# A change to a kernel

A Trainium2 kernel in Tile. Each change is traced through the code before it is run; then its result is given, and at the end why.

## The inputs

The reference program's inputs, by name, type and shape:

~~~text
x: float32 [64, 128, 256]
ctx_768: float32 [64, 128, 192]
L0_xattn_w_q: float32 [256, 1024]
L0_xattn_w_k: float32 [192, 1024]
L0_xattn_w_v: float32 [192, 1024]
L0_xattn_w_o: float32 [1024, 256]
L0_xattn_b_o: float32 [256]
L0_ffn_gate: float32 [256, 8]
L0_ffn_W1: float32 [8, 256, 512]
L0_ffn_b1: float32 [8, 512]
L0_ffn_W2: float32 [8, 512, 256]
L0_ffn_b2: float32 [8, 256]
~~~

## The kernel

This version passes the check below. Parts that the changes do not touch are left out, as marked.

~~~python
from contextlib import ExitStack
import concourse.bass as bass
import concourse.tile as tile
from concourse import mybir
from concourse.bass import ts
from concourse.masks import make_identity
from concourse._compat import with_exitstack
F32 = mybir.dt.float32
FR = mybir.dt.float32r
BF = mybir.dt.bfloat16
I32 = mybir.dt.int32
AF = mybir.ActivationFunctionType
ALU = mybir.AluOpType
AX = mybir.AxisListType
PSUM = bass.MemoryType.PSUM
TB = 384
class Side:
    PAUSE = "pause"
    def __init__(self, pieces):
        self.pieces, self.stage, self.waits, self.done = pieces, None, False, False
    def step(self):
        got = next(self.pieces, None)
        self.waits = got == self.PAUSE
        if got is None:
            self.done = True
        elif isinstance(got, str) and not self.waits:
            self.stage = got
        return got
    def spare(self):
        if self.done or self.stage is not None or self.waits:
            return 0
        got = self.step()
        return got if isinstance(got, float) else 0
    def finish(self):
        while not self.done and self.stage is None:
            self.step()
    def run(self, stage):
        self.finish()
        assert self.stage == stage, (self.stage, stage)
        self.stage = None
        self.step()
# ... lines 42 to 58 left out
):
    nc = tc.nc
    P = 128
    B, S, D = x.shape
    C = context.shape[2]
    INNER = w_q.shape[1]
    DH = 64
    E, _, H = W1.shape
    G = 4
    NG = B // G
    T = G * S
    ND = D // P
    CB = C - P
    NI = INNER // P
    NH = H // P
    SCALE = DH ** -0.5
    EPS = 1e-5
    NTOK = B * S
    AHEAD = T + TB
    REG = NTOK - T + AHEAD
    NB = (2 * NTOK + E * (TB - 1)) // TB
    NBU = 2 * NTOK // TB + E // 2
    NBA = 10
    NT = TB // P
    assert NB % 2 == NBU % 2 and AHEAD % P == 0
    RW = D + E + 1
    TOK = D + E
    keep = ctx.enter_context(tc.tile_pool(name="keep", bufs=1))
    slots = nc.dram_tensor("slots", (E * REG + TB, RW), F32, kind="Internal").ap()
    ident = keep.tile([P, P], F32, name="ident")
    make_identity(nc, ident)
    b1T = keep.tile([P, NH, E], F32, name="b1T")
    free = keep.tile([P, E], F32, name="free")
    for e in range(E):
        nc.gpsimd.memset(free[:, e : e + 1], float(e * REG))
    empty = keep.tile([P, NT, RW], F32, name="empty")
    nc.gpsimd.memset(empty, 0.0)
    def empties():
        emptyi = keep.tile([P, NT], I32, name="emptyi")
        nc.gpsimd.iota(emptyi, pattern=[[P, NT]], base=NTOK, channel_multiplier=1)
        nc.vector.tensor_copy(empty[:, :, TOK], emptyi)
        nc.sync.dma_start(out=slots[E * REG :].rearrange("(i p) d -> p i d", p=P), in_=empty)
        nc.sync.dma_start(out=out[NTOK:].rearrange("(i p) d -> p i d", p=P), in_=empty[:, :, 0:D])
    small = ctx.enter_context(tc.tile_pool(name="small", bufs=2))
    rows = ctx.enter_context(tc.tile_pool(name="rows", bufs=1))
    order = keep.tile([P, G, E], F32, name="order")
    for e in range(E):
        nc.gpsimd.memset(order[:, :, e : e + 1], float(E - e))
    ones = keep.tile([P, P], BF, name="ones")
    nc.vector.memset(ones, 1.0)
    tri = keep.tile([P, P], BF, name="tri")
    nc.gpsimd.affine_select(
        out=tri, in_=ones, pattern=[[1, P]], compare_op=ALU.is_gt, fill=0.0, base=0, channel_multiplier=-1
    )
    toki = rows.tile([P, NG * G], I32, tag="nT", name="toki")
    nc.gpsimd.iota(toki, pattern=[[P, NG * G]], base=0, channel_multiplier=1)
    tok = keep.tile([P, NG * G], F32, name="tok")
    nc.vector.tensor_copy(tok, toki)
    half = keep.tile([P, G], F32, name="half")
    nc.gpsimd.memset(half, -0.5)
    QP = P // 4
    wg = keep.tile([P, ND, QP], F32, name="wg")
    nc.gpsimd.memset(wg, 0.0)
    def layernorm(xs, dst, name):
        mv = small.tile([P, G, 2], F32, tag="mv", name=f"mv_{name}")
        st = small.tile([P, G, 6], F32, tag="st", name=f"st_{name}")
        for t in range(G):
            nc.vector.bn_stats(st[:, t], xs[:, t, :])
            yield 0.35
        for t in range(G):
            nc.vector.bn_aggr(mv[:, t, :], st[:, t])
        yield 0.4
        rs = small.tile([P, G], F32, tag="rs", name=f"rs_{name}")
        nc.vector.tensor_scalar(rs, mv[:, :, 1], EPS, None, ALU.add)
        nc.gpsimd.tensor_tensor(rs, rs, half, ALU.pow)
        yield Side.PAUSE
        for t in range(G):
            nc.vector.tensor_scalar(
                dst[:, t, 0:D], xs[:, t, :], mv[:, t, 0:1], rs[:, t : t + 1], ALU.subtract, ALU.mult
            )
            yield 0.35
    def flat(p):
        return p.rearrange("p t s -> p (t s)")
    scaled = []
    def best(g, n, score, hot):
        m = small.tile([P, G], F32, tag="m", name=f"m{n}_{g}")
        nc.vector.tensor_reduce(m, score, AX.X, ALU.max)
        yield 0.23
        key = small.tile([P, G, E], F32, tag="key", name=f"key{n}_{g}")
        nc.vector.tensor_tensor(key, score, m.unsqueeze(2).to_broadcast([P, G, E]), ALU.is_equal)
        yield 0.23
        nc.vector.tensor_tensor(key, key, order, ALU.mult)
        yield 0.23
        km = small.tile([P, G], F32, tag="km", name=f"km{n}_{g}")
# ... lines 153 to 156 left out
    def dispatch(g, xs):
        yield "out"
        nc.scalar.dma_start(
            out=out[g * T : (g + 1) * T].rearrange("(t p) d -> p t d", p=P), in_=xs
        )
        row = rows.tile([P, G, RW], F32, tag="row", name=f"row_{g}")
        yield from layernorm(xs, row, f"f{g}")
        nc.vector.tensor_copy(row[:, :, TOK], tok[:, ts(g, G)])
        yield "normalised"
        nT = rows.tile([P, ND, T], F32, tag="nT", name=f"nT_{g}")
        for c in range(ND):
            pt = ps_tr.tile([P, G, P], F32, tag="tr", name=f"np_{g}_{c}")
            for t in range(G):
                nc.tensor.transpose(pt[:, t, :], row[:, t, ts(c, P)], ident)
            (nc.scalar.copy if c == 0 else nc.vector.tensor_copy)(nT[:, c], flat(pt))
        yield "logits"
        pl = ps_mm.tile([P, T // 2], F32, tag="mm", name=f"pl_{g}")
        for h in range(2):
            for c in range(ND):
                nc.tensor.matmul(
                    pl[ts(2 * h + c, QP)], wg[:, c], nT[:, c, ts(h, T // 2)], start=True, stop=True
                )
        lg = nT[:, 0, 0 : T // 2]
        nc.scalar.copy(lg, pl)
        yield "turned"
        pg = ps_mm.tile([P, 2, P], F32, tag="mm", name=f"pg_{g}")
        for k in range(2):
            nc.tensor.transpose(pg[:, k], lg[:, ts(k, P)], ident)
        yield Side.PAUSE
        raw = small.tile([P, G, E], F32, tag="praw", name=f"praw_{g}")
        pgv = pg.rearrange("p k (h c e) -> p h k e c", h=2, c=ND)
        for h in range(2):
            nc.vector.tensor_reduce(raw[:, ts(h, 2)], pgv[:, h, :, 0:E], AX.X, ALU.add)
        yield 0.23
        m = small.tile([P, G], F32, tag="gm", name=f"gm_{g}")
        nc.vector.tensor_reduce(m, raw, AX.X, ALU.max)
        yield 0.23
        nc.vector.tensor_tensor(raw, raw, m.unsqueeze(2).to_broadcast([P, G, E]), ALU.subtract)
        yield "exp"
        nc.scalar.activation(raw, raw, AF.Exp)
        yield Side.PAUSE
        s = small.tile([P, G], F32, tag="gs", name=f"gs_{g}")
# ... lines 199 to 204 left out
        hot1 = small.tile([P, G, E], F32, tag="hot1", name=f"hot1_{g}")
        yield from best(g, 1, raw, hot1)
        rest = small.tile([P, G, E], F32, tag="rest", name=f"rest_{g}")
        nc.vector.scalar_tensor_tensor(rest, hot1, -2.0, raw, ALU.mult, ALU.add)
        yield 0.23
        hot2 = small.tile([P, G, E], F32, tag="hot2", name=f"hot2_{g}")
        yield from best(g, 2, rest, hot2)
        both = small.tile([P, G + 1, E], BF, tag="both", name=f"both_{g}")
# ... lines 213 to 215 left out
        pr = ps_mm.tile([P, G + 1, E], F32, tag="mm", name=f"pr_{g}")
        nc.tensor.matmul(pr, tri, both, start=True, stop=False)
# ... lines 218 to 221 left out
        slot = small.tile([P, G, E], F32, tag="slot", name=f"slot_{g}")
# ... lines 223 to 227 left out
        sel = small.tile([P, 2, G], F32, tag="sel", name=f"sel_{g}")
# ... lines 229 to 243 left out
        idx = small.tile([P, 2, G], I32, tag="idx", name=f"idx_{g}")
# ... lines 245 to 262 left out
    ps_mm = ctx.enter_context(tc.tile_pool(name="ps_mm", bufs=4, space=PSUM))
    ps_tr = ctx.enter_context(tc.tile_pool(name="ps_tr", bufs=2, space=PSUM))
    NK = -(-NTOK // TB)
    def numbered(meta, pattern, base, name):
        i = meta.tile([P] + [n for _, n in pattern], I32, tag=f"numbers{name[-1]}", name=f"{name}i")
        nc.gpsimd.iota(i, pattern=pattern, base=base, channel_multiplier=0)
        f = meta.tile([P] + [n for _, n in pattern], F32, name=name)
        nc.vector.tensor_copy(f, i)
        return f
    def schedule(meta, n, count, begin, name):
        blk = series["blk" + name]
        cum = meta.tile([P, E + 1], F32, name=f"cum{name}")
# ... lines 275 to 280 left out
        ge = meta.tile([P, n, E + 1], F32, name=f"ge{name}")
        nc.vector.tensor_tensor(ge, blk, cum.unsqueeze(1).to_broadcast([P, n, E + 1]), ALU.is_ge)
        yield 0.3
        hot = meta.tile([P, n, E], F32, name=f"hot{name}")
        nc.vector.tensor_tensor(hot, ge[:, :, 0:E], ge[:, :, 1:], ALU.subtract)
        shift = meta.tile([P, E], F32, name=f"shift{name}")
        nc.vector.scalar_tensor_tensor(shift, cum[:, 0:E], -float(TB), begin, ALU.mult, ALU.add)
        yield 0.3
        first = meta.tile([P, n, E], F32, name=f"first{name}")
# ... lines 290 to 295 left out
        nos = meta.tile([P, 2, n], F32, name=f"nos{name}")
# ... lines 297 to 302 left out
        nosi = meta.tile([P, 2, n], I32, name=f"nosi{name}")
        nc.vector.tensor_copy(nosi, nos)
        plan[name] = hot, nosi
    def prepare(meta, n, base, name):
        series["lim" + name] = numbered(meta, [[REG, E], [TB, NK]], base, f"lim{name}")
        series["blk" + name] = numbered(meta, [[1, n], [0, E + 1]], 0, f"blk{name}")
    def multiples(meta, op, name):
        lim = series["lim" + name]
        nc.vector.tensor_tensor(lim, lim, free.unsqueeze(2).to_broadcast([P, E, NK]), op)
        count = meta.tile([P, E], F32, name=f"count{name}")
        nc.vector.tensor_reduce(count, lim, AX.X, ALU.add)
        return count
    def full():
        plan["start"] = numbered(keep, [[REG, E]], 0, "startA")
        prepare(keep, NBA, TB, "A")
        yield Side.PAUSE
        count = multiples(keep, ALU.is_le, "A")
        yield Side.PAUSE
        yield from schedule(keep, NBA, count, plan["start"], "A")
    plan, series = {}, {}
    def prefill():
        freei = keep.tile([P, E], I32, name="freei")
        nc.vector.tensor_copy(freei, free)
        for e in range(E):
            r = nc.sync.value_load(freei[0:1, e : e + 1], min_val=e * REG, max_val=e * REG + NTOK - T)
            to = slots[bass.ds(r, AHEAD), :].rearrange("(i p) d -> p i d", p=P)
            for i in range(0, AHEAD // P, NT):
                n = min(NT, AHEAD // P - i)
                d = nc.sync.dma_start(out=to[:, i : i + n], in_=empty[:, 0:n])
                tc.add_to_no_dep_group("fill", d.ins)
                tc.declare_no_dep(d.ins, group="fill", reason="each expert has its own region, and each part its slots")
            yield
    def rest(meta):
        done = meta.tile([P, E], F32, name="done")
        nc.vector.tensor_reduce(done, plan["A"][0].rearrange("p n e -> p e n"), AX.X, ALU.add)
        count = multiples(meta, ALU.is_lt, "B")
        total = meta.tile([P, 1], F32, name="total")
        nc.vector.tensor_reduce(total, count, AX.X, ALU.add)
        plan["used"] = meta.tile([P, 1], I32, name="used")
        nc.vector.tensor_copy(plan["used"], total)
        nc.vector.tensor_tensor(count, count, done, ALU.subtract)
        begin = meta.tile([P, E], F32, name="begin")
        nc.vector.scalar_tensor_tensor(begin, done, float(TB), plan["start"], ALU.mult, ALU.add)
        for _ in schedule(meta, NB - NBA, count, begin, "B"):
            pass
    def of(b, what):
        hot, nosi = plan["A" if b < NBA else "B"]
        return (hot if what == "hot" else nosi), (b if b < NBA else b - NBA)
    behind = []
    def numbers(b):
        nosi, k = of(b, "nosi")
        r = nc.sync.value_load(nosi[0:1, 0, k : k + 1], min_val=0, max_val=E * REG)
        e = nc.sync.value_load(nosi[0:1, 1, k : k + 1], min_val=0, max_val=E - 1)
        return r, e
    def fetch(b):
        with tc.issue_after(behind[-1]) if behind else ExitStack():
            r, e = numbers(b)
        w1 = wpool.tile([P, ND, H], F32, tag="w1", name=f"w1_{b}")
# ... lines 361 to 364 left out
        xb = bpool.tile([P, NT, RW], F32, tag="xb", name=f"xb_{b}")
# ... lines 366 to 371 left out
    def fetch_second(b, e):
        w2 = wpool.tile([P, NH, D], F32, tag="w2", name=f"w2_{b}")
        nc.sync.dma_start(
            out=w2,
            in_=W2[bass.ds(e, 1)].rearrange("o (c p) d -> p (o c) d", p=P),
        )
        bb = wpool.tile([P, D], F32, tag="bb", name=f"bb_{b}", bufs=3)
        nc.sync.dma_start(out=bb, in_=b2[bass.ds(e, 1)].rearrange("o d -> (o d)").partition_broadcast(P))
        return w2, bb
    def split(hi, lo, src):
        nc.scalar.copy(hi, src)
        nc.vector.tensor_tensor(lo, src, hi.bitcast(F32), ALU.subtract)
    def prepare_first(b, xb, w1):
        x_hi = bpool.tile([P, ND, TB], FR, tag="x_hi", name=f"bx_hi_{b}")
        x_lo = bpool.tile([P, ND, TB], FR, tag="x_lo", name=f"bx_lo_{b}")
        w_hi = wpool.tile([P, ND, H], FR, tag="w1_hi", name=f"w1_hi_{b}")
        w_lo = wpool.tile([P, ND, H], FR, tag="w1_lo", name=f"w1_lo_{b}")
        bias = bpool.tile([P, NH], F32, tag="bias", name=f"bias_{b}")
        gt = bpool.tile([P, NT], F32, tag="gt", bufs=4, name=f"gt_{b}")
        tk = bpool.tile([P, NT], I32, tag="tk", bufs=4, name=f"tk_{b}")
        def parts():
            for c in range(ND):
                pt = ps_tr.tile([P, TB], F32, tag="tr", name=f"bxp_{b}_{c}")
# ... lines 395 to 398 left out
                if c == 0:
                    hot, k = of(b, "hot")
                    bs = bpool.tile([P, NH, E], F32, tag="bs", name=f"bs_{b}")
# ... lines 402 to 405 left out
                if c == 1:
                    hot, k = of(b, "hot")
                    gs = bpool.tile([P, NT, E], F32, tag="gs", name=f"gs_{b}")
# ... lines 409 to 415 left out
    def prepare_second(b, w2):
        w_hi = wpool.tile([P, NH, D], FR, tag="w2_hi", name=f"w2_hi_{b}")
        w_lo = wpool.tile([P, NH, D], FR, tag="w2_lo", name=f"w2_lo_{b}")
        def parts():
            for c in range(ND):
                half = ts(c, NH // ND)
                split(w_hi[:, half], w_lo[:, half], w2[:, half])
                yield
        return (w_hi, w_lo), parts()
    def first_layer(b, n, x_hi, x_lo, w_hi, w_lo, bias):
        ph = ps_mm.tile([P, TB], F32, tag="mm", name=f"ph_{b}_{n}")
# ... lines 427 to 432 left out
        h = hp.tile([P, TB], F32, tag="h", name=f"h_{b}_{n}")
        nc.scalar.activation(h, ph, AF.Relu, bias=bias[:, n : n + 1])
        h_hi = hp.tile([P, TB], FR, tag=f"h_hi{n}", name=f"h_hi_{b}_{n}")
        nc.scalar.activation(h_hi, ph, AF.Relu, bias=bias[:, n : n + 1])
        h_lo = hp.tile([P, TB], FR, tag=f"h_lo{n}", name=f"h_lo_{b}_{n}")
        nc.vector.tensor_tensor(h_lo, h, h_hi.bitcast(F32), ALU.subtract)
        return h_hi, h_lo
    def second_layer(b, t, hs, bb, w_hi, w_lo, gt, tk):
        y = bpool.tile([P, D], F32, tag="y", name=f"y_{b}_{t}", bufs=3)
        pool, tag = (ps_y, "y") if t < 2 else (ps_mm, "mm")
        py = pool.tile([P, D], F32, tag=tag, name=f"py_{b}_{t}")
# ... lines 444 to 460 left out
        tc.declare_no_dep(d.ins, group=f"combine{b}", reason="an expert has a token once")
    def experts(begin, end):
# ... lines 463 to 465 left out
        first, gated, parts = prepare_first(begin, *got[begin][:2])
        yield
        for _ in parts:
            yield
        pend = None
        for b in range(begin, end):
# ... lines 472 to 478 left out
            for n in range(NH):
                hs.append(first_layer(b, n, *first))
                next(parts if n < ND else parts2, None)
                if pend is not None and n > 0:
                    second_layer(pend[0], n - 1, *pend[1:])
                yield
# ... lines 485 to 490 left out
    with ExitStack() as ctx1:
        const = ctx1.enter_context(tc.tile_pool(name="const", bufs=1))
        xpool = ctx1.enter_context(tc.tile_pool(name="xpool", bufs=2))
        one = ctx1.enter_context(tc.tile_pool(name="one", bufs=1))
        two = ctx1.enter_context(tc.tile_pool(name="two", bufs=2))
        early = ctx1.enter_context(ExitStack())
        inputs = early.enter_context(tc.tile_pool(name="inputs", bufs=1, side="right"))
        inputs2 = early.enter_context(tc.tile_pool(name="inputs2", bufs=2, side="right"))
        ps_sc = early.enter_context(tc.tile_pool(name="ps_sc", bufs=1, space=PSUM))
        AB = 2
        def load_x(g):
            xs = xpool.tile([P, G, D], F32, tag="x", name=f"x_{g}")
            nc.sync.dma_start(out=xs, in_=x[g * G : (g + 1) * G].rearrange("b p d -> p b d"))
            return xs
        def load_context(g):
            cs = inputs.tile([P, G, 2 * P], F32, tag="ctx", name=f"ctx_{g}")
            src = context[g * G : (g + 1) * G].rearrange("b p d -> p b d")
            nc.sync.dma_start(out=cs[:, :, 0:C], in_=src)
            nc.sync.dma_start(out=cs[:, :, C : C + CB], in_=src[:, :, P:C])
            return cs
        def halves(dst_hi, dst_lo, src, scale=1.0):
            nc.scalar.mul(dst_hi, src, scale)
            nc.vector.scalar_tensor_tensor(dst_lo, src, scale, dst_hi.bitcast(F32), ALU.mult, ALU.subtract)
        def weights(n, parts, scale=1.0):
            hi = inputs.tile([P, 2, INNER], FR, name=f"w{n}_hi")
            lo = inputs.tile([P, 2, INNER], FR, name=f"w{n}_lo")
            def columns():
                for k in range(2):
                    cols = ts(k, INNER // 2)
                    raw = two.tile([P, 2, INNER // 2], F32, tag="at", bufs=AB, name=f"w{n}_{k}")
                    for r, c, src in parts:
                        nc.sync.dma_start(out=raw[r, c], in_=src[:, cols])
                    yield
                    halves(hi[:, :, cols], lo[:, :, cols], raw, scale)
                    yield
            return (hi, lo), columns()
        def query_weights():
            return weights("q", [(slice(0, P), c, w_q[ts(c, P)]) for c in range(ND)], SCALE)
        def context_weights(n, w):
            lower, upper = slice(0, CB), slice(CB, P)
            return weights(n, [(slice(0, P), 0, w[0:P]), (lower, 1, w[P:C]), (upper, 1, w[P:C])])
        def output_weights():
            hi = const.tile([P, NI, D], FR, name="wo_hi")
            lo = const.tile([P, NI, D], FR, name="wo_lo")
            wov = w_o.rearrange("(c p) n -> p c n", p=P)
            for c in range(2):
                raw = two.tile([P, NI // 2, D], F32, tag="at", bufs=AB, name=f"wo_{c}")
                nc.sync.dma_start(out=raw, in_=wov[:, ts(c, NI // 2)])
                halves(hi[:, ts(c, NI // 2)], lo[:, ts(c, NI // 2)], raw)
            return hi, lo
        def first_bias():
            b1r = const.tile([E * NH, P], F32, name="b1r")
            nc.sync.dma_start(out=b1r, in_=b1.rearrange("e (c p) -> (e c) p", p=P))
            b1p = ps_mm.tile([P, E, NH], F32, tag="mm", name="b1p")
            nc.tensor.transpose(b1p.rearrange("p e n -> p (e n)"), b1r, ident[: E * NH, : E * NH])
            nc.vector.tensor_copy(b1T, b1p.rearrange("p e n -> p n e"))
        turned = []
        def context_side(g):
            cs = cin.pop(g)
            pt = ps_tr.tile([P, G, P], F32, tag="tr", name=f"cap_{g}")
            for t in range(G):
                nc.tensor.transpose(pt[:, t, :], cs[:, t, 0:P], ident)
            a_hi = inputs2.tile([P, T], FR, tag="ca_hi", name=f"ca_hi_{g}")
            nc.scalar.copy(a_hi, flat(pt))
            a_lo = inputs2.tile([P, T], FR, tag="ca_lo", name=f"ca_lo_{g}")
            nc.vector.tensor_tensor(a_lo, flat(pt), a_hi.bitcast(F32), ALU.subtract)
            pt = ps_tr.tile([P, G, P], F32, tag="tr", name=f"cbp_{g}")
            for t in range(G):
                nc.tensor.transpose(pt[:, t, :], cs[:, t, P : 2 * P], ident)
            b = inputs2.tile([P, T], FR, tag="cb", name=f"cb_{g}")
            turned.append(nc.scalar.copy(b, flat(pt)).ins)
            nc.vector.tensor_tensor(b[CB:P], flat(pt)[CB:P], b.bitcast(F32)[CB:P], ALU.subtract)
            return a_hi, a_lo, b
        def normalised(g):
            xn = inputs.tile([P, G, D], F32, tag="xn", name=f"xn_{g}")
            return xn, Side(layernorm(xin[g], xn, f"a{g}"))
        def add_bias(g):
            with tc.issue_after(scaled[-1]):
                nc.gpsimd.tensor_tensor(xin[g], xin[g], bo.unsqueeze(1).to_broadcast([P, G, D]), ALU.add)
        def query_side(g, xn):
            hi = inputs.tile([P, ND, T], FR, tag="x_hi", name=f"x_hi_{g}")
            lo = inputs.tile([P, ND, T], FR, tag="x_lo", name=f"x_lo_{g}")
            def parts():
                for c in range(ND):
                    pt = ps_tr.tile([P, G, P], F32, tag="tr", name=f"xp_{g}_{c}")
                    for t in range(G):
                        nc.tensor.transpose(pt[:, t, :], xn[:, t, ts(c, P)], ident)
                    turned.append(nc.scalar.copy(hi[:, c], flat(pt)).ins)
                    nc.vector.tensor_tensor(lo[:, c], flat(pt), hi[:, c].bitcast(F32), ALU.subtract)
                    yield
            return (hi, lo), parts()
        def context_terms(c, w, cols_c, cols_w):
            a_hi, a_lo, b = c
            hi, lo = w
            return [
                (a_hi[:, cols_c], hi[:, 0, cols_w]),
                (a_lo[:, cols_c], hi[:, 0, cols_w]),
                (a_hi[:, cols_c], lo[:, 0, cols_w]),
                (b[:, cols_c], hi[:, 1, cols_w]),
                (b[0:CB, cols_c], lo[0:CB, 1, cols_w]),
            ]
        def values(g, n, t, c):
            u = n * G + t
            v = one.tile([P, 512], F32, tag=f"v{n}{t}", name=f"v_{g}_{n}_{t}")
            pv = ps_mm.tile([P, 512], F32, tag="mm", name=f"pv_{g}_{u}")
            terms = context_terms(c, wv, ts(t, P), ts(n, 512))
            for k, (a, w) in enumerate(terms):
                nc.tensor.matmul(pv, a, w, start=(k == 0), stop=(k == len(terms) - 1))
            if t%2==1:
                nc.vector.tensor_copy(v, pv)
            else:
                nc.scalar.copy(v, pv)
            vs[n, t] = v
        def project_queries(g, i, xT):
            hi, lo = xT
            pq = ps_mm.tile([P, T], F32, tag="mm", name=f"pq_{g}_{i}")
            terms = []
            for k in range(ND):
                terms += [
                    (wq_hi[:, k, ts(i, P)], hi[:, k]),
                    (wq_hi[:, k, ts(i, P)], lo[:, k]),
                    (wq_lo[:, k, ts(i, P)], hi[:, k]),
                ]
            for k, (w, a) in enumerate(terms):
                nc.tensor.matmul(pq, w, a, start=(k == 0), stop=(k == len(terms) - 1))
            q = inputs2.tile([P, 2, T], FR, tag="q", bufs=QB, name=f"q_{g}_{i}")
            nc.scalar.copy(q[:, 0], pq)
            nc.vector.tensor_tensor(q[:, 1], pq, q.bitcast(F32)[:, 0], ALU.subtract)
            qs = []
            for h in range(2):
                qs.append(inputs2.tile([P, T], FR, tag=f"qs{h}", bufs=SB, name=f"qs_{g}_{i}_{h}"))
                for u in range(2):
                    nc.sync.dma_start(out=qs[h].bitcast(F32)[ts(u, DH)], in_=q.bitcast(F32)[ts(h, DH), u])
            return qs
        def project_keys(g, i, c):
            pk = ps_mm.tile([P, T], F32, tag="mm", name=f"pk_{g}_{i}")
            terms = context_terms(c, wk, slice(0, T), ts(i, P))
            for k, (a, w) in enumerate(terms):
                nc.tensor.matmul(pk, w, a, start=(k == 0), stop=(k == len(terms) - 1))
            pkt = pk.rearrange("p (t k) -> p t k", k=S)
            k = inputs2.tile([P, G, 2, S], FR, tag="k", bufs=QB, name=f"k_{g}_{i}")
            nc.scalar.copy(k[:, :, 0], pkt)
            nc.vector.tensor_tensor(k[:, :, 1], pkt, k.bitcast(F32)[:, :, 0], ALU.subtract)
            ks = []
            for h in range(2):
                ks.append(inputs2.tile([P, G, 2, S], FR, tag=f"ks{h}", bufs=SB + 1, name=f"ks_{g}_{i}_{h}"))
                for u in range(2):
                    nc.sync.dma_start(out=ks[h].bitcast(F32)[ts(u, DH)], in_=k.bitcast(F32)[ts(h, DH)])
            return ks
        def scores(g, i, h, qs, ks):
            if h == 0:
                at[g * NI + i] = two.tile([P, 2, G, S], F32, tag="at", bufs=AB, name=f"at_{g}_{i}")
                sums[g * NI + i] = small.tile([P, 2, G], F32, tag="sm", name=f"sm_{g}_{i}")
            a = at[g * NI + i][:, h]
            sc = ps_sc.tile([P, G, 2, S], F32, tag="sc", name=f"sc_{g}_{i}_{h}")
            for t in range(G):
                nc.tensor.matmul(
                    sc[:, t].rearrange("p u k -> p (u k)"),
                    qs[h][:, ts(t, P)],
                    ks[h][:, t].rearrange("p u k -> p (u k)"),
                    start=True,
                    stop=True,
                )
            nc.scalar.copy(a, sc[:, :, 1])
            mx = small.tile([P, G], F32, tag="mx", name=f"mx_{g}_{i}_{h}")
            nc.vector.tensor_tensor(a, sc[:, :, 0], a, ALU.add)
            nc.vector.tensor_reduce(mx, a, AX.X, ALU.max, negate=True)
            return mx
        def weights_of(g, i, h, mx):
            a, sm = at[g * NI + i], sums[g * NI + i]
            for t in range(G):
                nc.scalar.activation(
                    a[:, h, t], a[:, h, t], AF.Exp, bias=mx[:, t : t + 1], accum_out=sm[:, h, t : t + 1]
                )
        def scale(g, i, h):
            a, sm = at[g * NI + i], sums[g * NI + i]
            rc = small.tile([P, G], F32, tag="rc", name=f"rc_{g}_{i}_{h}")
            nc.vector.reciprocal(rc, sm[:, h])
            d = nc.gpsimd.tensor_tensor(a[:, h], a[:, h], rc.unsqueeze(2).to_broadcast([P, G, S]), ALU.mult)
            scaled.append(d.ins)
        def turn(g, i, at):
            aT = []
            for h in range(2):
                pt = ps_tr.tile([P, G, S], F32, tag="tr", name=f"atp_{g}_{i}_{h}")
                for t in range(G):
                    nc.tensor.transpose(pt[:, t, :], at[:, h, t], ident)
                a = two.tile([P, G, S], F32, tag="aT", name=f"aT_{g}_{i}_{h}")
                turned.append(nc.scalar.copy(a, pt).ins)
                aT.append(a)
            return aT
        def mix(g, i, aT):
            col = i * P % 512
            po = ps_mm.tile([P, T], F32, tag="mm", name=f"av_{g}_{i}")
            for t in range(G):
                for h in range(2):
                    nc.tensor.matmul(
                        po[ts(h, DH), ts(t, P)],
                        vs[i * P // 512, t][:, col + h * DH : col + (h + 1) * DH],
                        aT[h][:, t, :],
                        start=True,
                        stop=True,
                    )
            hi = one.tile([P, T], FR, tag=f"o_hi{i % NO}", name=f"o_hi_{g}_{i}")
            nc.scalar.copy(hi, po)
            lo = one.tile([P, T], FR, tag=f"o_lo{i % NO}", name=f"o_lo_{g}_{i}")
            nc.vector.tensor_tensor(lo, po, hi.bitcast(F32), ALU.subtract)
            return hi, lo
        outputs = {}
        NO = 2
        def project(g, t, oT):
            po, first = outputs.get((g, t), (None, 0))
            for i in range(first, len(oT)):
                if i % NO == 0:
                    po = ps_mm.tile([P, D], F32, tag="mm", name=f"po_{g}_{t}_{i}")
                hi, lo = oT[i]
                terms = [(hi, wo_hi), (hi, wo_lo), (lo, wo_hi)]
                for k, (a, w) in enumerate(terms):
                    nc.tensor.matmul(
                        po, a[:, ts(t, P)], w[:, i], start=(i % NO + k == 0), stop=(i % NO == NO - 1 and k == 2)
                    )
                if i % NO == NO - 1:
                    nc.vector.tensor_tensor(xin[g][:, t, :], po, xin[g][:, t, :], ALU.add)
            outputs[g, t] = po, len(oT)
        NJ = NG * NI
        cT, xT, vs, qk, keys, at, sums = {}, {}, {}, {}, {}, {}, {}
        QB, SB = 2, 2
        wk, wk_parts = context_weights("k", w_k)
        wv, wv_parts = context_weights("v", w_v)
        (wq_hi, wq_lo), wq_parts = query_weights()
        with tc.manual_schedule():
            cin = {0: load_context(0)}
            next(wk_parts)
            next(wv_parts)
            xin = {0: load_x(0)}
            next(wq_parts)
            cT[0] = context_side(0)
            next(wk_parts)
            next(wv_parts)
            xn, norm = normalised(0)
            norm.finish()
            ks = [project_keys(0, i, cT[0]) for i in range(2)]
            next(wq_parts)
            for t in range(G):
                values(0, 0, t, cT[0])
            xT[0], parts = query_side(0, xn)
            for _ in parts:
                pass
            for i in range(2):
                qk[i] = project_queries(0, i, xT[0]), ks[i]
            bo = const.tile([P, D], F32, name="bo")
            nc.sync.dma_start(out=bo, in_=b_o.partition_broadcast(P))
        for parts in (wk_parts, wq_parts, wv_parts):
            for _ in parts:
                pass
        for i in range(2):
            qs, ks = qk.pop(i)
            for h in range(2):
                weights_of(0, i, h, scores(0, i, h, qs, ks))
                if (i, h) != (1, 0):
                    scale(0, i, h)
        add_bias(0)
        qk[2] = project_queries(0, 2, xT[0]), project_keys(0, 2, cT[0])
        keys[3] = project_keys(0, 3, cT[0])
        wo_hi, wo_lo = output_weights()
        first_bias()
        cin[1] = load_context(1)
        nc.sync.dma_start(out=wg[:, :, 0:E], in_=gate.rearrange("(c p) e -> p c e", p=P))
        empties()
        oT = []
        routing = norm = Side(iter(()))
        def spare(time):
            while time > 0:
                left = time
                for side in (routing, norm):
                    time -= side.spare()
                if time == left:
                    break
            for side in (routing, norm):
                side.waits = False
        ctx2 = ExitStack()
        ctx2.enter_context(tc.manual_schedule(engines={mybir.EngineType.PE, mybir.EngineType.Activation, mybir.EngineType.DVE}))
        for j in range(NJ):
            if j == NJ:
                ctx2.close()
            g, i = divmod(j, NI)
            g2 = (j - 1) // NI
            more = g + 1 < NG
            route = routing.run if j >= NI else lambda stage: None
            spare([1.5,1.5][i % 2])
            if j + 1 < NJ:
                scale(*divmod(j + 1, NI), 0)
            if j + 3 < NJ:
                g3, i3 = divmod(j + 3, NI)
                qk[j + 3] = project_queries(g3, i3, xT[g3]), keys.pop(j + 3)
            if j + 4 < NJ:
                g3, i3 = divmod(j + 4, NI)
                keys[j + 4] = project_keys(g3, i3, cT[g3])
            if i == 4:
                route("exp")
# ... lines 790 to 794 left out
            spare([0.4,0][i % 2])
            aT = turn(g, i, at.pop(j))
            if j + 2 < NJ:
                qs, ks = qk.pop(j + 2)
                mx = scores(*divmod(j + 2, NI), 0, qs, ks)
            if i == 4 and more:
                norm.finish()
                xT[g + 1], parts = query_side(g + 1, xn)
                for _ in parts:
                    pass
            if 0 < j < NJ - 1:
                weights_of(*divmod(j + 1, NI), 1, mxb)
            if i % NO == 0 and j > 0:
                for t in range(2, G):
                    project(g2, t, oT)
                if i == 0:
                    routing = Side(dispatch(g2, xin.pop(g2)))
                    routing.finish()
                    oT = []
# ... lines 814 to 816 left out
            if 0 < j < NJ - 1:
                scale(*divmod(j + 1, NI), 1)
            if i < G:
                values(g, 1, i, cT[g])
            elif more:
                values(g + 1, 0, i - G, cT[g + 1])
            if g == 0 and i == 2:
                cT[1] = context_side(1)
            if i == 6 and g + 2 < NG:
                cT[g + 2] = context_side(g + 2)
# ... lines 827 to 833 left out
            spare([0.6, 0.6][i % 2])
            if j + 2 < NJ:
                mxb = scores(*divmod(j + 2, NI), 1, qs, ks)
                weights_of(*divmod(j + 2, NI), 0, mx)
            if i == 0 and j > 0:
                routing.run("out")
            if i > 5:
                route("scatter")
            if more:
                if i == 1:
                    xin[g + 1] = load_x(g + 1)
                elif i == 2:
                    xn, norm = normalised(g + 1)
                elif i == 4:
                    add_bias(g + 1)
                    if g + 2 < NG:
                        cin[g + 2] = load_context(g + 2)
            if not more and i == 1:
                norm = Side(full())
            if not more and i == 6:
                routing.finish()
                fills = prefill()
                next(fills)
            if not more and i == 5:
                norm.finish()
                early.close()
                wpool = ctx.enter_context(tc.tile_pool(name="wpool", bufs=2, side="right"))
                bpool = ctx.enter_context(tc.tile_pool(name="bpool", bufs=2, side="right"))
                hp = ctx.enter_context(tc.tile_pool(name="hp", bufs=2, side="right"))
                ps_y = ctx.enter_context(tc.tile_pool(name="ps_y", bufs=2, space=PSUM))
                meta = ctx.enter_context(tc.tile_pool(name="meta", bufs=1, side="right"))
                prepare(meta, NB - NBA, 0, "B")
                work = experts(0, NBU)
                next(work)
            if not more and i > 5:
                next(work)
                next(work)
        if NJ >= NJ:
            ctx2.close()
        for t in range(G):
            project(NG - 1, t, oT)
        routing = Side(dispatch(NG - 1, xin.pop(NG - 1)))
        routing.run("out")
        routing.finish()
    for n, _ in enumerate(work):
        next(fills, None)
        if routing.stage and n % 2 == 0:
            routing.run(routing.stage)
# ... lines 882 to 885 left out
    for b in range(NBU, NB, 2):
        with tc.If(used > b):
            for _ in experts(b, min(b + 2, NB)):
                pass
_INS = [
    "x", "ctx_768", "L0_xattn_w_q", "L0_xattn_w_k", "L0_xattn_w_v", "L0_xattn_w_o", "L0_xattn_b_o",
    "L0_ffn_gate", "L0_ffn_W1", "L0_ffn_b1", "L0_ffn_W2", "L0_ffn_b2",
]
def kernel(**inputs):
    import numpy as _np
    import concourse.bacc as _bacc
    import concourse.tile as _tile
    from concourse import mybir as _mybir
    from concourse.bass_utils import run_bass_kernel_spmd as _run
    nc = _bacc.Bacc("TRN2", target_bir_lowering=False, num_devices=1)
    arrays, args = {}, []
    for name in _INS:
        a = _np.ascontiguousarray(inputs[name])
        arrays[f"in_{name}_dram"] = a
        args.append(nc.dram_tensor(f"in_{name}_dram", a.shape, _mybir.dt.from_np(a.dtype), kind="ExternalInput").ap())
    b, s, d = inputs["x"].shape
    args.append(nc.dram_tensor("out_dram", (b * s + TB, d), _mybir.dt.float32, kind="ExternalOutput").ap())
# ... lines 908 to 912 left out
~~~

## The check

Each version is built for the chip and then run in the instruction-level simulator with its race detector on. The run must end, and the outputs must be finite and agree with the reference within bounds. A version can fail by a data race, a semaphore race, a deadlock, NaN or inf, wrong values, a read of memory that it has not written, or a refusal by the build. The simulator fills memory that was never written with NaN and refuses most reads of bytes that still belong to an earlier tile. Tile gives a tile its slot at its first write; tiles of one tag take their slots in the order in which the code first writes them, while other ready work may be reordered; a deadlock over slots is found when the kernel is built.

## Change 1, to the kernel above

~~~diff
--- before.py
+++ after.py
@@ -110,7 +110,7 @@
     nc.gpsimd.affine_select(
         out=tri, in_=ones, pattern=[[1, P]], compare_op=ALU.is_gt, fill=0.0, base=0, channel_multiplier=-1
     )
-    toki = rows.tile([P, NG * G], I32, tag="nT", name="toki")
+    toki = keep.tile([P, NG * G], I32, name="toki")
     nc.gpsimd.iota(toki, pattern=[[P, NG * G]], base=0, channel_multiplier=1)
     tok = keep.tile([P, NG * G], F32, name="tok")
     nc.vector.tensor_copy(tok, toki)
@@ -133,10 +133,11 @@
         nc.gpsimd.tensor_tensor(rs, rs, half, ALU.pow)
         yield Side.PAUSE
         for t in range(G):
-            nc.vector.tensor_scalar(
+            last = nc.vector.tensor_scalar(
                 dst[:, t, 0:D], xs[:, t, :], mv[:, t, 0:1], rs[:, t : t + 1], ALU.subtract, ALU.mult
             )
             yield 0.35
+        return last.ins
     def flat(p):
         return p.rearrange("p t s -> p (t s)")
     scaled = []
@@ -160,8 +161,9 @@
             out=out[g * T : (g + 1) * T].rearrange("(t p) d -> p t d", p=P), in_=xs
         )
         row = rows.tile([P, G, RW], F32, tag="row", name=f"row_{g}")
-        yield from layernorm(xs, row, f"f{g}")
-        nc.vector.tensor_copy(row[:, :, TOK], tok[:, ts(g, G)])
+        last = yield from layernorm(xs, row, f"f{g}")
+        with ExitStack() if g < NG - 1 else tc.issue_after(last):
+            nc.vector.tensor_copy(row[:, :, TOK], tok[:, ts(g, G)])
         yield "normalised"
         nT = rows.tile([P, ND, T], F32, tag="nT", name=f"nT_{g}")
         for c in range(ND):
@@ -508,24 +510,26 @@
             nc.sync.dma_start(out=cs[:, :, 0:C], in_=src)
             nc.sync.dma_start(out=cs[:, :, C : C + CB], in_=src[:, :, P:C])
             return cs
-        def halves(dst_hi, dst_lo, src, scale=1.0):
-            nc.scalar.mul(dst_hi, src, scale)
-            nc.vector.scalar_tensor_tensor(dst_lo, src, scale, dst_hi.bitcast(F32), ALU.mult, ALU.subtract)
-        def weights(n, parts, scale=1.0):
+        def halves(dst_hi, dst_lo, src, engine):
+            nc.scalar.copy(dst_hi, src)
+            engine.tensor_tensor(dst_lo, src, dst_hi.bitcast(F32), ALU.subtract)
+        def raw_tile(shape, tag, name):
+            pool = {"row": rows, "nT": rows, "x": xpool, "at": two}[tag]
+            return pool.tile(shape, F32, tag=tag, bufs={"at": AB, "x": 2}.get(tag, 1), name=name)
+        def weights(n, parts):
             hi = inputs.tile([P, 2, INNER], FR, name=f"w{n}_hi")
             lo = inputs.tile([P, 2, INNER], FR, name=f"w{n}_lo")
-            def columns():
-                for k in range(2):
-                    cols = ts(k, INNER // 2)
-                    raw = two.tile([P, 2, INNER // 2], F32, tag="at", bufs=AB, name=f"w{n}_{k}")
-                    for r, c, src in parts:
-                        nc.sync.dma_start(out=raw[r, c], in_=src[:, cols])
-                    yield
-                    halves(hi[:, :, cols], lo[:, :, cols], raw, scale)
-                    yield
-            return (hi, lo), columns()
+            raws = {}
+            def load(k, queue, tag):
+                raws[k] = raw_tile([P, 2, INNER // 2], tag, f"w{n}_{k}")
+                for r, c, src in parts:
+                    queue.dma_start(out=raws[k][r, c], in_=src[:, ts(k, INNER // 2)])
+            def split(k, engine=nc.vector):
+                cols = ts(k, INNER // 2)
+                halves(hi[:, :, cols], lo[:, :, cols], raws.pop(k), engine)
+            return (hi, lo), load, split
         def query_weights():
-            return weights("q", [(slice(0, P), c, w_q[ts(c, P)]) for c in range(ND)], SCALE)
+            return weights("q", [(slice(0, P), c, w_q[ts(c, P)]) for c in range(ND)])
         def context_weights(n, w):
             lower, upper = slice(0, CB), slice(CB, P)
             return weights(n, [(slice(0, P), 0, w[0:P]), (lower, 1, w[P:C]), (upper, 1, w[P:C])])
@@ -533,11 +537,13 @@
             hi = const.tile([P, NI, D], FR, name="wo_hi")
             lo = const.tile([P, NI, D], FR, name="wo_lo")
             wov = w_o.rearrange("(c p) n -> p c n", p=P)
-            for c in range(2):
-                raw = two.tile([P, NI // 2, D], F32, tag="at", bufs=AB, name=f"wo_{c}")
-                nc.sync.dma_start(out=raw, in_=wov[:, ts(c, NI // 2)])
-                halves(hi[:, ts(c, NI // 2)], lo[:, ts(c, NI // 2)], raw)
-            return hi, lo
+            raws = {}
+            def load(c, queue, tag):
+                raws[c] = raw_tile([P, NI // 2, D], tag, f"wo_{c}")
+                queue.dma_start(out=raws[c], in_=wov[:, ts(c, NI // 2)])
+            def split(c, engine):
+                halves(hi[:, ts(c, NI // 2)], lo[:, ts(c, NI // 2)], raws.pop(c), engine)
+            return (hi, lo), load, split
         def first_bias():
             b1r = const.tile([E * NH, P], F32, name="b1r")
             nc.sync.dma_start(out=b1r, in_=b1.rearrange("e (c p) -> (e c) p", p=P))
@@ -554,13 +560,14 @@
             nc.scalar.copy(a_hi, flat(pt))
             a_lo = inputs2.tile([P, T], FR, tag="ca_lo", name=f"ca_lo_{g}")
             nc.vector.tensor_tensor(a_lo, flat(pt), a_hi.bitcast(F32), ALU.subtract)
+            yield
             pt = ps_tr.tile([P, G, P], F32, tag="tr", name=f"cbp_{g}")
             for t in range(G):
                 nc.tensor.transpose(pt[:, t, :], cs[:, t, P : 2 * P], ident)
             b = inputs2.tile([P, T], FR, tag="cb", name=f"cb_{g}")
             turned.append(nc.scalar.copy(b, flat(pt)).ins)
             nc.vector.tensor_tensor(b[CB:P], flat(pt)[CB:P], b.bitcast(F32)[CB:P], ALU.subtract)
-            return a_hi, a_lo, b
+            yield a_hi, a_lo, b
         def normalised(g):
             xn = inputs.tile([P, G, D], F32, tag="xn", name=f"xn_{g}")
             return xn, Side(layernorm(xin[g], xn, f"a{g}"))
@@ -614,8 +621,8 @@
             for k, (w, a) in enumerate(terms):
                 nc.tensor.matmul(pq, w, a, start=(k == 0), stop=(k == len(terms) - 1))
             q = inputs2.tile([P, 2, T], FR, tag="q", bufs=QB, name=f"q_{g}_{i}")
-            nc.scalar.copy(q[:, 0], pq)
-            nc.vector.tensor_tensor(q[:, 1], pq, q.bitcast(F32)[:, 0], ALU.subtract)
+            nc.scalar.mul(q[:, 0], pq, SCALE)
+            nc.vector.scalar_tensor_tensor(q[:, 1], pq, SCALE, q.bitcast(F32)[:, 0], ALU.mult, ALU.subtract)
             qs = []
             for h in range(2):
                 qs.append(inputs2.tile([P, T], FR, tag=f"qs{h}", bufs=SB, name=f"qs_{g}_{i}_{h}"))
@@ -714,48 +721,65 @@
         NJ = NG * NI
         cT, xT, vs, qk, keys, at, sums = {}, {}, {}, {}, {}, {}, {}
         QB, SB = 2, 2
-        wk, wk_parts = context_weights("k", w_k)
-        wv, wv_parts = context_weights("v", w_v)
-        (wq_hi, wq_lo), wq_parts = query_weights()
+        wk, load_wk, split_wk = context_weights("k", w_k)
+        wv, load_wv, split_wv = context_weights("v", w_v)
+        (wq_hi, wq_lo), load_wq, split_wq = query_weights()
+        (wo_hi, wo_lo), load_wo, split_wo = output_weights()
         with tc.manual_schedule():
+            xin = {0: load_x(0)}
             cin = {0: load_context(0)}
-            next(wk_parts)
-            next(wv_parts)
-            xin = {0: load_x(0)}
-            next(wq_parts)
-            cT[0] = context_side(0)
-            next(wk_parts)
-            next(wv_parts)
+            load_wk(0, nc.sync, "at")
+            load_wq(0, nc.sync, "row")
+            load_wv(0, nc.sync, "at")
+            load_wv(1, nc.sync, "x")
             xn, norm = normalised(0)
+            while not norm.waits:
+                norm.step()
+            context_a = context_side(0)
+            next(context_a)
             norm.finish()
-            ks = [project_keys(0, i, cT[0]) for i in range(2)]
-            next(wq_parts)
-            for t in range(G):
-                values(0, 0, t, cT[0])
+            cT[0] = next(context_a)
+            split_wk(0)
             xT[0], parts = query_side(0, xn)
             for _ in parts:
                 pass
-            for i in range(2):
-                qk[i] = project_queries(0, i, xT[0]), ks[i]
+            keys[0] = project_keys(0, 0, cT[0])
+            split_wq(0)
+            qk[0] = project_queries(0, 0, xT[0]), keys.pop(0)
+            load_wk(1, nc.sync, "nT")
+            keys[1] = project_keys(0, 1, cT[0])
+            split_wv(0, nc.gpsimd)
+            qk[1] = project_queries(0, 1, xT[0]), keys.pop(1)
+            load_wq(1, nc.sync, "at")
+            keys[2] = project_keys(0, 2, cT[0])
+            values(0, 0, 0, cT[0])
+            qs, ks = qk.pop(0)
+            mx = scores(0, 0, 0, qs, ks)
+            split_wv(1, nc.gpsimd)
+            values(0, 0, 1, cT[0])
+            mxb = scores(0, 0, 1, qs, ks)
+            weights_of(0, 0, 0, mx)
+            scale(0, 0, 0)
+            values(0, 0, 2, cT[0])
+            qk[2] = project_queries(0, 2, xT[0]), keys.pop(2)
+            values(0, 0, 3, cT[0])
+            keys[3] = project_keys(0, 3, cT[0])
+            qs, ks = qk.pop(1)
+            load_wo(0, nc.scalar, "row")
+            mx = scores(0, 1, 0, qs, ks)
+            weights_of(0, 0, 1, mxb)
+            scale(0, 0, 1)
+            split_wk(1, nc.gpsimd)
+            values(0, 1, 0, cT[0])
             bo = const.tile([P, D], F32, name="bo")
-            nc.sync.dma_start(out=bo, in_=b_o.partition_broadcast(P))
-        for parts in (wk_parts, wq_parts, wv_parts):
-            for _ in parts:
-                pass
-        for i in range(2):
-            qs, ks = qk.pop(i)
-            for h in range(2):
-                weights_of(0, i, h, scores(0, i, h, qs, ks))
-                if (i, h) != (1, 0):
-                    scale(0, i, h)
+            nc.scalar.dma_start(out=bo, in_=b_o.partition_broadcast(P))
+            load_wo(1, nc.scalar, "nT")
+            mxb = scores(0, 1, 1, qs, ks)
+            weights_of(0, 1, 0, mx)
+            split_wq(1, nc.gpsimd)
+            split_wo(0, nc.gpsimd)
+            split_wo(1, nc.gpsimd)
         add_bias(0)
-        qk[2] = project_queries(0, 2, xT[0]), project_keys(0, 2, cT[0])
-        keys[3] = project_keys(0, 3, cT[0])
-        wo_hi, wo_lo = output_weights()
-        first_bias()
-        cin[1] = load_context(1)
-        nc.sync.dma_start(out=wg[:, :, 0:E], in_=gate.rearrange("(c p) e -> p c e", p=P))
-        empties()
         oT = []
         routing = norm = Side(iter(()))
         def spare(time):
@@ -767,10 +791,11 @@
                     break
             for side in (routing, norm):
                 side.waits = False
+        EV = 1
         ctx2 = ExitStack()
         ctx2.enter_context(tc.manual_schedule(engines={mybir.EngineType.PE, mybir.EngineType.Activation, mybir.EngineType.DVE}))
         for j in range(NJ):
-            if j == NJ:
+            if j == NJ-1:
                 ctx2.close()
             g, i = divmod(j, NI)
             g2 = (j - 1) // NI
@@ -802,7 +827,7 @@
                 xT[g + 1], parts = query_side(g + 1, xn)
                 for _ in parts:
                     pass
-            if 0 < j < NJ - 1:
+            if j < NJ - 1:
                 weights_of(*divmod(j + 1, NI), 1, mxb)
             if i % NO == 0 and j > 0:
                 for t in range(2, G):
@@ -814,16 +839,17 @@
             if i == 2:
                 route("normalised")
             spare([1.0,1.0][i % 2])
-            if 0 < j < NJ - 1:
+            if j < NJ - 1:
                 scale(*divmod(j + 1, NI), 1)
             if i < G:
-                values(g, 1, i, cT[g])
+                if j >= EV:
+                    values(g, 1, i, cT[g])
             elif more:
                 values(g + 1, 0, i - G, cT[g + 1])
             if g == 0 and i == 2:
-                cT[1] = context_side(1)
+                *_, cT[1] = context_side(1)
             if i == 6 and g + 2 < NG:
-                cT[g + 2] = context_side(g + 2)
+                *_, cT[g + 2] = context_side(g + 2)
             oT.append(mix(g, i, aT))
             if i == 2:
                 route("logits")
@@ -840,6 +866,13 @@
             if i > 5:
                 route("scatter")
             if more:
+                if j == 0:
+                    cin[1] = load_context(1)
+                    nc.sync.dma_start(out=wg[:, :, 0:E], in_=gate.rearrange("(c p) e -> p c e", p=P))
+                if j == 5:
+                    first_bias()
+                if j == 6:
+                    empties()
                 if i == 1:
                     xin[g + 1] = load_x(g + 1)
                 elif i == 2:
@@ -868,7 +901,7 @@
             if not more and i > 5:
                 next(work)
                 next(work)
-        if NJ >= NJ:
+        if NJ-1 >= NJ:
             ctx2.close()
         for t in range(G):
             project(NG - 1, t, oT)
~~~

### Trace

1. The hunks, in order.
 - `toki` moves from `rows` tag "nT" to `keep`.
 - `layernorm` returns its last instruction. `dispatch` wraps the `row[:, :, TOK]` copy in `tc.issue_after(last)` for the last group.
 - `halves` takes an engine and has no scale. `raw_tile` puts raw weights into `rows` tags "row" and "nT", `xpool` tag "x" and `two` tag "at". `weights` and `output_weights` return load and split functions.
 - `context_side` becomes a generator with two yields.
 - `project_queries` applies `SCALE` when it empties PSUM.
 - The prologue is rewritten inside `tc.manual_schedule()`, with head pairs 0 and 1 interleaved with the weight loads.
 - In the loop, `ctx2.close()` comes at `NJ-1`, the `0 < j` guards go, `EV = 1` skips one `values`, and `load_context(1)`, the gate load, `first_bias` and `empties` move in.
 - The closing `if NJ >= NJ` becomes `if NJ-1 >= NJ`.

2. `toki` in `keep` is written by `iota` and read by `tensor_copy(tok, toki)`. It adds NG*G*4 bytes per partition, which is small. Tag "nT" now starts with raw weights.

3. `last = yield from layernorm(...)` receives `last.ins`, because G = 4 trips bind `last`. `Side` iterates the same generators with `next(..., None)`, so a return value counts as the end. The DVE copy into column TOK follows writes to columns 0:D, so the extra edge agrees with code order.

4. Is the scale still applied exactly once? `query_weights` no longer passes SCALE. `nc.scalar.mul(q[:, 0], pq, SCALE)` gives hi, and `scalar_tensor_tensor` gives pq*SCALE - hi. The scores therefore carry SCALE once. The DVE instruction has one PSUM tensor input and one SBUF input, within the limit the Trainium skill's PSUM page states (at most one tensor input from PSUM).

5. Could `halves` on `nc.gpsimd` break a rule? Its operands are `raws` (SBUF), `hi` and `lo` (SBUF), so the ban on GpSimd touching PSUM is not met. The Trainium skill does not say anything about float32r output there. Nothing printed refuses it.

6. `context_side(0)`: the first `next` gives the `a` parts and the second returns the tuple, after which the generator is abandoned. `*_, cT[1] = context_side(1)` takes the last yield, which is the tuple. `while not norm.waits: norm.step()` stops at `Side.PAUSE`, and `norm.finish()` completes the rest. `xn` is complete before `query_side`.

7. Slots of the one-buffer tags and "x".
 - "row": wq_0, then wo_0. `split_wq(0)` stands before `load_wo(0, nc.scalar, "row")`, so wq_0 is freed by earlier work.
 - "nT": wk_1, then wo_1. `split_wk(1, nc.gpsimd)` stands before `load_wo(1, nc.scalar, "nT")`, so the ACT queue waits only on Pool work whose ACT half has already been issued.
 - "x": x_0 and wv_1 fill two slots. `split_wv(1)` precedes `load_x(1)` at j = 1.
 These close.

8. Slots of "at" in `two`. `AB = 2` stands unchanged, and both `raw_tile` (`{"at": AB, "x": 2}`) and `scores` (`two.tile(..., tag="at", bufs=AB)`) use it. First writes in code order:
 - #1 wk_0, by `load_wk(0, nc.sync, "at")`, slot 0.
 - #2 wv_0, by `load_wv(0, nc.sync, "at")`, slot 1.
 - #3 wq_1, by `load_wq(1, nc.sync, "at")`. `split_wk(0)` stands earlier, so slot 0 becomes free.
 - #4 at_0_0, first written by `nc.scalar.copy(a, sc[:, :, 1])` in `scores(0, 0, 0, ...)`. `split_wv(0, nc.gpsimd)` stands earlier, so slot 1 becomes free.
 - #5 at_0_1, first written by the same ACT copy in `mx = scores(0, 1, 0, qs, ks)`. Which of #3 and #4 is released by then?

9. Readers of #4, at_0_0: `weights_of` and `scale` of head pair 0, then `turn(g, i, at.pop(j))` at j = 0, whose PE transposes read both halves. That is in the loop, after the prologue, so slot 1 stays held.

10. Readers of #3, wq_1: only `split_wq(1, nc.gpsimd)`, that is `nc.scalar.copy(dst_hi, src)` on ACT and a Pool subtract. That line stands after `mxb = scores(0, 1, 1, qs, ks)` and `weights_of(0, 1, 0, mx)`, so after #5's first write. Slot 0 stays held.

11. Could the ACT copy of wq_1 overtake the copy into at_0_1? Both lie inside `with tc.manual_schedule():` with no `engines=` restriction, so ACT keeps code order. The Trainium skill's PSUM page also states that ScalarE's queue is strict FIFO. ACT at at_0_1 therefore waits for a slot whose release needs a later ACT instruction.

12. Could another assignment escape? wq_1 written after at_0_1 would contradict first writes in code order within a tag. at_0_0 cannot be released first: `turn` at j = 0 needs `weights_of(0, 0, 1, mxb)` on ACT, which stands after `scores(0, 1, 0)`, so it is stuck behind the same copy. Three live tiles want two slots, and the cycle stands on every schedule.

13. Contrast with the old order: its raw q columns were split in full by `for parts in (wk_parts, wq_parts, wv_parts)` before any `scores`. No raw tile was then live when at_0_1 was first written.

14. Other rings. "qs0" and "qs1" with SB = 2: the third query pair, `qk[2]`, follows both scores of head pair 0, which read the first pair. "ks" with 3 buffers: `keys[3]` also follows them. Both close. `v10` is written once by `values(0, 1, 0)`, and `if j >= EV` skips the repeat at j = 0.

15. Loop indices. At j = 0, `weights_of(0, 1, 1, mxb)` uses the prologue's `mxb`, and `scale(0, 1, 0)` follows the prologue's `weights_of(0, 1, 0, mx)`. `keys[4]` reads columns 512 to 639 of wk, written by `split_wk(1)`. `first_bias` at j = 5 and `empties` at j = 6 precede the experts, whose printed start is in the last group at i = 5. `ctx2.close()` runs once at `j == NJ-1`, and the false `if NJ-1 >= NJ` avoids a second close.

16. Weighing: arithmetic, indices and the other tags close. The "at" ring does not: at_0_1 needs a third slot while wq_1 and at_0_0 are live, and wq_1's release sits later on ACT in fixed order. The float32r output on Pool is only an unsupported worry. The forecast is a slot deadlock found at the build.

Verdict before the run: it deadlocks (chance of passing: 5 in 100).

### Result

The version deadlocked.

~~~text
DeadlockException: Deadlock detected!
Tile both_2_4346 (needed by I-4347, InstMemset from kernel.py::215) is waiting for a slot of tag 'both' of pool 'small' (bufs=2); all of that tag's slots are held by both_0_2134, both_1_3240.
Tile limAi_17145 (needed by I-17146, InstIota from kernel.py::270) is waiting for a slot of tag 'numbersA' of pool 'keep' (bufs=1); all of that tag's slots are held by startAi_17141.
Tile ctx_2_1063 (needed by I-1064, InstDMACopy from kernel.py::510) is waiting for a slot of tag 'ctx' of pool 'inputs' (bufs=1); all of that tag's slots are held by ctx_1_541.
Tile sc_0_1_1_426 (needed by I-427, InstMatmult from kernel.py::654) is waiting for a slot of tag 'sc' of pool 'ps_sc' (bufs=1); all of that tag's slots are held by sc_0_1_0_396.
Tile at_0_1_394 (needed by I-401, InstTensorCopy from kernel.py::661) is waiting for a slot of tag 'at' of pool 'two' (bufs=2); all of that tag's slots are held by at_0_0_308, wq_1_282.
Tile qs_0_3_1_465 (needed by I-466, InstDMACopy from kernel.py::630) is waiting for a slot of tag 'qs1' of pool 'inputs2' (bufs=2); all of that tag's slots are held by qs_0_1_1_279, qs_0_2_1_366.
Tile x_2_1677 (needed by I-1678, InstDMACopy from kernel.py::505) is waiting for a slot of tag 'x' of pool 'xpool' (bufs=2); all of that tag's slots are held by x_0_139, x_1_645.
If the tiles on a line above must be live at the same time, raise bufs= for their tag or give some of them another tag.
  line 941, in kernel: with _tile.TileContext(nc) as tc:
~~~

## Trying a fix

Steps 8 to 12 found this fault: at_0_1_394 waits for tag 'at' (bufs=2), held by at_0_0_308 and wq_1_282. `split_wq(1, nc.gpsimd)` must precede `scores(0, 1, 0)`; moving it needs no further SBUF.

~~~diff
--- before.py
+++ after.py
@@ -767,4 +767,5 @@
             qs, ks = qk.pop(1)
             load_wo(0, nc.scalar, "row")
+            split_wq(1, nc.gpsimd)
             mx = scores(0, 1, 0, qs, ks)
             weights_of(0, 0, 1, mxb)
@@ -777,5 +778,4 @@
             mxb = scores(0, 1, 1, qs, ks)
             weights_of(0, 1, 0, mx)
-            split_wq(1, nc.gpsimd)
             split_wo(0, nc.gpsimd)
             split_wo(1, nc.gpsimd)
~~~

Both readers of wq_1 now precede the first write of at_0_1, and the slot for its load is freed by `split_wk(0)`. The Pool work before it needs only work that stands earlier in the code, so no new cycle appears. No space or count changes. The remaining risk is a fault hidden so far: the Pool's float32r output, or a slot order in the left-out loop lines. A pass is likely. Chance of passing: 85 in 100.

The patched version passed the check.

The passing run confirms that moving `split_wq(1, nc.gpsimd)` before `scores(0, 1, 0, qs, ks)` cures the deadlock and that no hidden fault fails the check; the patched version was not run on a chip. The patch gives up the later place of this split: its ACT copy now precedes `weights_of(0, 0, 1, mxb)`, and its Pool subtract precedes `scale(0, 0, 1)`. A third "at" buffer is another place to mend; its space was not tested.

## Why change 1 failed

The deciding rule comes from the stated check: tiles of one tag are first written in code order. The unrestricted `manual_schedule` keeps ACT in code order too, so a wait there for a later ACT instruction cannot end.

Before the change, `for parts in (wk_parts, wq_parts, wv_parts)` finished with the raw tiles of `w_k`, `w_q` and `w_v` before any `scores`; those of `w_o` came after the prologue's `scores`.

On a chip. The build stops while the instructions are being ordered, so no program exists and nothing reaches a chip.

On a chip. The build stops while the instructions are being ordered, so no program exists and nothing reaches a chip.

The trace in hindsight. The verdict before the run was right. Steps 8 to 12 decided it, and they hold on the point that matters: five first writes over two slots.

Step 14 is false in "`v10` is written once by `values(0, 1, 0)`": that holds for group 0 alone, since `if j >= EV` lets `values(g, 1, i, cT[g])` write the tag again at i = 0 of each later group. Step 9's list of readers omits the `tensor_tensor` and `tensor_reduce` in `scores`; the conclusion stands without them.

The doubt of steps 5 and 16 about a float32r output on Pool is settled for the build and simulator: the patched version keeps every split that change 1 put on `nc.gpsimd` and passes; `split_wk(0)` and `split_wq(0)` use `nc.vector`. No step of the finding rested on left-out lines.

To carry over. When staged weights share a tag with working tiles and a prologue is reordered under a manual schedule, list the tag's first writes in code order and check that, for each one needing a reused slot, some earlier tile can be released: none of its uses may stand behind that first write on an in-order engine, or wait, even through other engines, for work that does.
